# A change to a kernel

A Trainium2 kernel in raw Bass. Each change is traced through the code before it is run; then its result is given, and at the end why.

## The inputs

From the reference program:

~~~python
kernel_name = 'mk_hybrid_d1_jaxref_r8_fc5d6f'
~~~

The reference program's inputs, by name, type and shape:

~~~text
L0_attn_a_x: float32 [1, 2048, 128]
L0_attn_a_adaptive_scale: float32 [16]
L0_attn_a_Wq: float32 [1024, 128]
L0_attn_a_bq: float32 [1024]
L0_attn_a_Wk: float32 [1024, 128]
L0_attn_a_bk: float32 [1024]
L0_attn_a_Wv: float32 [1024, 128]
L0_attn_a_bv: float32 [1024]
L0_attn_a_Wo: float32 [128, 1024]
L0_attn_a_bo: float32 [128]
L0_attn_a_gamma: float32 [128]
L0_attn_a_beta: float32 [128]
L0_attn_b_w_aq: float32 [128, 8, 128]
L0_attn_b_w_ak: float32 [128, 8, 128]
L0_attn_b_w_av: float32 [128, 8, 128]
L0_attn_b_w_ao: float32 [8, 128, 128]
L0_ffn_W1: float32 [128, 512]
L0_ffn_b1: float32 [512]
L0_ffn_W2: float32 [512, 128]
L0_ffn_b2: float32 [128]
~~~

## The kernel

This version passes the check below. Parts that the changes do not touch are left out, as marked.

~~~python
from contextlib import ExitStack
import numpy as np
import concourse.bass as bass
from concourse import mybir
F32 = mybir.dt.float32
F32R = mybir.dt.float32r
F16 = mybir.dt.float16
I32 = mybir.dt.int32
ALU = mybir.AluOpType
ACT = mybir.ActivationFunctionType
X_AXIS = mybir.AxisListType.X
P = 128
T = 2048
D = 128
TILES = T // P
BLK = 512
BLOCKS = T // BLK
BT = BLK // P
# ... lines 19 to 25 left out
SLOTS_A = 4
LAG_A = 3
PR_SLOTS = 3
HEAD_STEPS = (0, 4)
# ... lines 30 to 36 left out
HB, DB = 8, 128
V1B_AT = 2
V2B_AT = V1B_AT + DB
VB = V2B_AT + DB
# ... lines 41 to 45 left out
SLOTS_B = 4
PR_SLOTS_B = 3
INTER = 512
CH = INTER // P
SETTLE = [("y", 0), ("y", 1), ("y", 2), ("x", 0), ("x", 1), ("y", 3), ("x", 2), ("x", 3)]
SLOTS_LN = 8
# ... lines 52 to 57 stand in the diff
def ring_items_a(ul, step, first, last):
    hs, qb = divmod(ul, BLOCKS)
# ... lines 60 to 69 left out
    if not (last and hs == 1) and qb < 3 and step in HEAD_STEPS:
        part = HEAD_STEPS.index(step)
# ... lines 72 to 85 left out
        for step, words in enumerate(steps):
# ... lines 87 to 106 left out
    for item in ITEMS_OF_PLAN_B[qb, step]:
# ... lines 108 to 110 left out
        if item[0] in ("turned", "output") and first and ul == 0:
# ... lines 112 to 120 left out
    return sum(len(items_of(ul, s, False, last)) for ul in range(units) for s in range(steps_of(ul)))
# ... lines 122 to 135 left out
    for it in range(ITER_A):
        for ul in range(UNITS_A):
# ... lines 138 to 149 left out
PLACES_B = [(it, ul, step) for it in range(ITER_B) for ul in range(UNITS_B) for step in range(steps_b(ul % BLOCKS))]
def number_items_b():
    items_at, rows_of, values_of, n = {}, {0: ROWS_LEAD_B, 1: LEAD_B - 1}, {0: VALUES_AT[BLOCKS - 1]}, LEAD_B
    for g, (it, ul, step) in enumerate(PLACES_B):
        items_at[g] = []
        for item in ring_items_b(ul, step, it == 0, it == ITER_B - 1):
# ... lines 156 to 162 left out
ITEMS_B, ROWS_OF_B, VALUES_OF_B, END_B = number_items_b()
# ... lines 164 to 169 left out
def projects_before(g, delay):
    if g < delay:
        return []
    it, ul, step = PLACES_B[g - delay]
    return [(it * 2 + ul // BLOCKS, n, item[1]) for n, item in ITEMS_B[g - delay] if item[0] == "project"]
def build(nc, x, adaptive_scale, Wq, bq, Wk, bk, Wv, bv, Wo, bo, gamma, beta,
          w_aq, w_ak, w_av, w_ao, W1, b1, W2, b2, rope_cos, rope_sin, out):
    ctx = ExitStack()
    with ctx:
        def sb(name, shape, dt=F32):
            return ctx.enter_context(nc.sbuf_tensor(name, shape, dt))
        def pb(name, shape):
            return ctx.enter_context(nc.psum_tensor(name, shape, F32))
        def sem(name):
            return ctx.enter_context(nc.semaphore(name))
        X = sb("X", [P, TILES, D])
        XN = sb("XN", [P, TILES, D])
        XNT = sb("XNT", [P, T])
        VP = sb("VP", [P, 2, TILES, VCOL], F16)
        PAB = sb("PAB", [P, TILES * VB])
        PBUF = sb("PBUF", [P, 3 * 2 * BLK])
        WHB = sb("WHB", [P, HB, 3 * DB], F16)
# ... lines 192 to 202 stand in the diff
        PR = sb("PR", [P, 2, 2 * BLK])
        VF = sb("VF", [P, 2, BLK])
        F = sb("F", [P, 2, BLK])
        HS = sb("HS", [P, BLOCKS, BLK], F16)
        LS = sb("LS", [P, BLOCKS, BLK], F16)
# ... lines 208 to 217 left out
        exp_scale = sb("exp_scale", [P, HA])
        lifts = sb("lifts", [P, HA])
# ... lines 220 to 226 stand in the diff
        bo_b = sb("bo_b", [P, D])
# ... lines 228 to 234 stand in the diff
        std = sb("std", [P, SLOTS_LN, BT])
        rstd = sb("rstd", [P, SLOTS_LN, BT])
# ... lines 237 to 240 left out
        ones_f = sb("ones_f", [P, P])
# ... lines 242 to 261 left out
        QKB = SHARED[:, HA * WCOL:HA * WCOL + HA]
# ... lines 263 to 265 left out
        XH, XL = XNT[:, 0:T // 2].bitcast(F16), XNT[:, T // 2:T].bitcast(F16)
# ... lines 267 to 272 left out
        PA = PAB[:, 0:half_ab].bitcast(F16).rearrange("p (s q) -> p s q", s=SLOTS_A)
        PB = PAB[:, half_ab:2 * half_ab].bitcast(F16).rearrange("p (s q) -> p s q", s=SLOTS_A)
# ... lines 275 to 279 left out
        PAH = PBUF[:, 0:2 * BLK].bitcast(F16).rearrange("p (s q) -> p s q", s=SLOTS_B)
        PAL = PBUF[:, 2 * BLK:4 * BLK].bitcast(F16).rearrange("p (s q) -> p s q", s=SLOTS_B)
        SWAP = PR[:, 1, :].rearrange("p (s q) -> p s q", s=2)
        HSF = HS[:, :, :].rearrange("p a q -> p (a q)").bitcast(F32).rearrange("p (s q) -> p s q", s=2)
        F_LEAD = [F[:, 0, :], F[:, 1, :], VF[:, 0, :], VF[:, 1, :]]
# ... lines 285 to 291 stand in the diff
        OO = pb("OO", [P, 2 * BLK])
        O = [OO[:, 0:BLK], OO[:, BLK:2 * BLK]]
        RING3 = [RING[0], RING[1], O[1]]
        QUARTER = [ST[i // 2][:, (i % 2) * BLK:(i % 2 + 1) * BLK] for i in range(4)]
        SB = [QUARTER[0], QUARTER[1]]
# ... lines 297 to 302 stand in the diff
        c_in = sem("c_in")
# ... lines 304 to 309 stand in the diff
        wb_high = sem("wb_high")
# ... lines 311 to 324 left out
        xn_ready = sem("xn_ready")
        xnt_put = sem("xnt_put")
        xnt_ready = sem("xnt_ready")
# ... lines 328 to 342 left out
        xh_ready = sem("xh_ready")
# ... lines 344 to 350 left out
        a2_ready = sem("a2_ready")
# ... lines 352 to 358 stand in the diff
        class Phase:
            pass
        def phase(n):
            s = Phase()
            s.ring_put = sem(f"ring_put_{n}")
            s.ring_taken = sem(f"ring_taken_{n}")
# ... lines 365 to 374 left out
        sa, sbb = phase("a"), phase("b")
        def wait(eng, s, value):
            if not isinstance(value, int) or value > 0:
                eng.wait_ge(s, value)
        def move_queries(eng, hs, blk):
            q = slice(blk * BLK, (blk + 1) * BLK)
            high, low = HS[:, blk, :], LS[:, blk, :]
# ... lines 382 to 384 left out
        def move_keys(eng, hs, blk, moved):
            q = slice(blk * BLK, (blk + 1) * BLK)
            high, low = HS[:, blk, :], LS[:, blk, :]
# ... lines 388 to 392 left out
        def _(sp):
            xin = x[0].rearrange("(t p) c -> p t c", p=P)
            for b in range(BLOCKS):
                sp.dma_start(X[:, b * BT:(b + 1) * BT, :], xin[:, b * BT:(b + 1) * BT, :]).then_inc(x_in[b], 16)
            sp.dma_start(wqk_raw[0:DA, :, :], Wq.rearrange("(h d) c -> d h c", d=DA)).then_inc(w_in, 16)
            sp.dma_start(wqk_raw[DA:P, :, :], Wk.rearrange("(h d) c -> d h c", d=DA)).then_inc(w_in, 16)
            sp.dma_start(braw[:, 0:DA], bq.rearrange("(h d) -> h d", d=DA)).then_inc(w_in, 16)
            sp.dma_start(braw[:, DA:P], bk.rearrange("(h d) -> h d", d=DA)).then_inc(w_in, 16)
            sp.dma_start(sraw, adaptive_scale.partition_broadcast(P)).then_inc(w_in, 16)
            sp.dma_start(wv_raw, Wv.rearrange("(j p) c -> p j c", p=P)).then_inc(vw_in, 16)
            sp.dma_start(wo_raw, Wo.rearrange("p (j c) -> p j c", c=P)).then_inc(vw_in, 16)
            sp.dma_start(bv_col[:, :], bv.rearrange("(j p) -> p j", p=P), allow_slow_non_contiguous=True
# ... lines 405 to 413 stand in the diff
            sp.dma_start(WQKB[:, :, 1, :], w_ak).then_inc(bweights, 16)
            sp.dma_start(WVB, w_av).then_inc(bweights, 16)
            sp.wait_ge(sa.ring_taken, 1)
            move_queries(sp, 0, 0)
            for blk in range(2, BLOCKS):
                sp.wait_ge(sa.ring_taken, blk + 1)
# ... lines 420 to 422 left out
            for g in range(ITER_A * G_A):
                head = g // STEPS_A // BLOCKS
                for n, item in ITEMS_A[g]:
                    if item[0] == "project":
                        sp.wait_ge(sa.ring_taken, n + 1)
                        wait(sp, sa.scores, head * BLOCKS * STEPS_A)
                        move_keys(sp, (head + 1) % 2, item[1], parts_moved)
                        move_queries(sp, (head + 1) % 2, item[1])
            wait(sp, sa.ring_taken, END_A)
            sp.dma_start(COS, rope_cos).then_inc(bweights, 16)
            sp.dma_start(SIN, rope_sin).then_inc(bweights, 16)
            sp.dma_start(WAO, w_ao.rearrange("h d m -> d h m")).then_inc(bweights, 16)
            oout = out[0].rearrange("(t p) c -> p t c", p=P)
            for b in range(BLOCKS):
                wait(sp, x_ready, BLOCKS + b + 1)
                sp.dma_start(oout[:, b * BT:(b + 1) * BT, :], X[:, b * BT:(b + 1) * BT, :]).then_inc(out_done, 16)
            wait(sp, out_done, 16 * BLOCKS)
        @block.gpsimd
        def _(pool):
            tick = [0]
            def link(ins):
                tick[0] += 1
                ins.then_inc(pchain, 1)
                pool.wait_ge(pchain, tick[0])
# ... lines 447 to 489 left out
            def scale_weights_b(head):
# ... lines 491 to 495 left out
                pool.tensor_tensor(wb_tmp[:, head % 2, 2 * DB:3 * DB], WVB[:, head, :],
                                   b_up[:, at:at + 1].broadcast_to((P, DB)), ALU.mult).then_inc(wb_put, 1)
# ... lines 498 to 511 left out
            def add_b2(r, b):
                pool.wait_ge(xn_ready, (1 + 2 * r) * BLOCKS + b + 1)
                a = X[:, b * BT:(b + 1) * BT, :]
                pool.tensor_tensor(a, a, b2_b[:, :].unsqueeze(1).broadcast_to((P, BT, D)), ALU.add).then_inc(xb2, 1)
            half = DB // 2
            pool.wait_ge(wb_low, 1)
            for part, src in enumerate((WHB, WLB)):
# ... lines 519 to 526 stand in the diff
            def low_b(hs, j, index, f):
                q = slice(j // 2 * BLK, (j // 2 + 1) * BLK)
                high, low = ((QH16, QL16), (KH16, KL16))[j % 2]
                pool.wait_ge(sbb.high_ready, index + 1)
                pool.tensor_tensor(low[hs][:, q], f, high[hs][:, q], ALU.subtract
# ... lines 532 to 538 left out
            pool.wait_ge(x_ready, BLOCKS)
            pool.memset(VBS[:, :, :, 0:V1B_AT], 1.0).then_inc(ones_set, 1)
            for g, (it, ul, step) in enumerate(PLACES_B):
                c0 = max(0, step - BT * (ul % BLOCKS)) * P
                pool.wait_ge(sbb.exps, g + 1)
                wait(pool, sbb.pv, g - SLOTS_B + 1)
                pool.tensor_tensor(PAL[:, g % SLOTS_B, c0:BLK], PRB[g % PR_SLOTS_B][:, c0:BLK],
                                   PAH[:, g % SLOTS_B, c0:BLK], ALU.subtract).then_inc(p_low_ready_b, 1)
                prepared = it * 2 + ul // BLOCKS + 2
                if prepared < HB and (ul % BLOCKS, step) == (2, 7):
                    scale_weights_b(prepared)
                if prepared < HB and (ul % BLOCKS, step) == (3, 0):
                    low_weights_b(prepared)
                for head, n, j in projects_before(g, 1):
# ... lines 553 to 560 stand in the diff
                act.wait_ge(var_ready, n + 1)
                slot = n % SLOTS_LN
                act.activation(std[:, slot, :], meanvar[:, slot, :, 1], ACT.Sqrt, bias=eps[:, :]
                               ).then_inc(std_ready, 1)
            def transposed_block(n, bank):
                act.wait_ge(xnt_put, n + 1)
                b = n % BLOCKS
                act.activation(XNT[:, b * BLK:(b + 1) * BLK], bank, ACT.Copy).then_inc(xnt_ready, 1)
            def normalise(n, b, src, signal):
                slot = n % SLOTS_LN
                act.wait_ge(shift_ready, n + 1)
                for i in range(BT):
                    ins = act.activation(XN[:, b * BT + i, :], src[:, b * BT + i, :], ACT.Identity,
                                         bias=shift[:, slot, i:i + 1], scale=rstd[:, slot, i:i + 1])
# ... lines 575 to 582 left out
            for half in range(2):
                act.activation(PAB[:, half * 8 * P:(half + 1) * 8 * P].rearrange("p (h c) -> p h c", c=P),
                               wqk_raw[:, half * 8:half * 8 + 8, :], ACT.Square, scale=16.0).then_inc(squared, 1)
# ... lines 586 to 588 left out
            def high_block(n, bank):
                act.wait_ge(xnt_put, n + 1)
                q = slice(n % BLOCKS * BLK, (n % BLOCKS + 1) * BLK)
                act.activation(XH[:, q], bank[:, :], ACT.Copy).then_inc(xh_ready, 1)
# ... lines 593 to 598 left out
            for b in range(2):
                high_block(2 + b, O[b])
                act.wait_ge(sa.ring_taken, b + 1)
                move_keys(act, 0, b, keys_lead)
            act.wait_ge(vscale_ready, 2)
            for i in range(2):
                act.wait_ge(wt_put, 4 + i + 1)
                act.activation(WH[:, i * 8:(i + 1) * 8, WV_AT:WCOL], QUARTER[i].rearrange("p (a c) -> p a c", c=DA),
                               ACT.Copy, scale=vup[:, 0:1]).then_inc(wv_high, 1)
            for i in range(2):
                act.wait_ge(wt_put, 6 + i + 1)
                act.activation(WoT[:, i * 4:i * 4 + 4, :], QUARTER[2 + i].rearrange("p (a c) -> p a c", c=P),
                               ACT.Copy, scale=vdown[:, 0:1]).then_inc(wt_act, 1)
            act.wait_ge(bweights, 48)
# ... lines 613 to 618 stand in the diff
                act.wait_ge(sa.scores, g + 1)
                head = u // BLOCKS
                scale = exp_scale[:, head:head + 1]
                act.activation(PRA[g % PR_SLOTS], ST[step % 2][:, :], ACT.Exp, scale=scale)
# ... lines 623 to 634 stand in the diff
            def high_weights_b(head):
                act.wait_ge(wb_put, head + 1)
                act.activation(WHB[:, head, :], wb_tmp[:, head % 2, :], ACT.Copy).then_inc(wb_high, 1)
# ... lines 638 to 653 left out
            transposed_block(BLOCKS, O[0][:, :])
            deviations(BLOCKS + 6)
# ... lines 656 to 662 stand in the diff
            normalise_settled(7)
            relus(0, 1)
            transposed_block(BLOCKS + 3, O[0][:, :])
# ... lines 666 to 672 left out
            def high_part_b(hs, j, index, scores_before, f):
                act.wait_ge(sbb.rope_summed, index + 1)
                wait(act, sbb.scores, scores_before)
                q = slice(j // 2 * BLK, (j // 2 + 1) * BLK)
                high = (QH16, KH16)[j % 2]
                act.activation(high[hs][:, q], f, ACT.Copy).then_inc(sbb.high_ready, 1)
            def values_high_b(hs, part, bank, item):
                act.wait_ge(sbb.ring_put, item + 1)
                act.activation(VBS[:, hs, part * BT:(part + 1) * BT, V1B_AT:V2B_AT],
                               bank[:, :].rearrange("p (t c) -> p t c", c=DB), ACT.Copy).then_inc(vb_high, 1)
# ... lines 683 to 708 left out
            for g, (it, ul, step) in enumerate(PLACES_B):
# ... lines 710 to 712 left out
                scale = exp_scale_b[:, head:head + 1]
                wait(act, p_low_ready_b, g - PR_SLOTS_B + 1)
                act.wait_ge(sbb.scores, g + 1)
                act.activation(PRB[g % PR_SLOTS_B][:, c0:BLK], SB[g % 2][:, c0:BLK], ACT.Exp, scale=scale)
                wait(act, sbb.pv, g - SLOTS_B + 1)
                act.activation(PAH[:, g % SLOTS_B, c0:BLK], SB[g % 2][:, c0:BLK], ACT.Exp, scale=scale
                               ).then_inc(sbb.exps, 1)
# ... lines 720 to 725 stand in the diff
                    for b in range(2):
                        deviations(4 * BLOCKS + b)
                for phead, n, j in projects_before(g, 3):
                    high_part_b((phead + 1) % 2, j, (phead + 1) * 2 * BLOCKS + j, phead * (G_B // 2),
# ... lines 730 to 736 stand in the diff
            relus(1, 1)
            for b in range(2, BLOCKS):
# ... lines 739 to 741 left out
        def _(dve):
            tick = [0]
            def link(ins):
                ins.then_inc(chain, 1)
                tick[0] += 1
                dve.wait_ge(chain, tick[0])
# ... lines 748 to 835 left out
            def low_block(count, b, bank):
                dve.wait_ge(xh_ready, count)
                q = slice(b * BLK, (b + 1) * BLK)
                dve.tensor_tensor(XL[:, q], bank[:, :], XH[:, q], ALU.subtract).then_inc(xnt_ready, 1)
# ... lines 840 to 847 left out
            def take_projected_a(head, blk, bank, item):
# ... lines 849 to 852 left out
                bias = QKB[:, head:head + 1]
# ... lines 854 to 871 left out
            def take_max_a(bank, item, i, unit):
                dve.wait_ge(sa.ring_put, item + 1)
                dve.reduce_max(maxes[:, i // BLOCKS, i % BLOCKS:i % BLOCKS + 1], bank[:, :], X_AXIS
                               ).then_inc(sa.ring_taken, 1)
                if i == 15:
                    dve.wait_ge(sa.ring_taken, item + 1)
# ... lines 878 to 880 left out
            def take_rows(s, bank, item, dst, lift):
                dve.wait_ge(s.ring_put, item + 1)
                rows = bank[0:BT, 0:P].unsqueeze(1).broadcast_to((BT, BT, P))
                dve.scalar_tensor_tensor(dst.rearrange("p (a c) -> p a c", c=P), rows, lift, rowmask[:, :, :],
                                         ALU.add, ALU.mult).then_inc(s.ring_taken, 1)
            def take_turned(s, bank, item):
                dve.wait_ge(s.ring_put, item + 1)
                dve.tensor_copy(AT[:, :], bank[:, :]).then_inc(s.ring_taken, 1)
            def take_turned_b(bank, item, head):
                dve.wait_ge(sbb.ring_put, item + 1)
                at = 2 * HB + head
                dve.tensor_scalar(AT[:, :], bank[:, :], b_down[:, at:at + 1], None, ALU.mult
                                  ).then_inc(sbb.ring_taken, 1)
            def sum_squares_b(i):
# ... lines 895 to 905 stand in the diff
                if part == 0:
                    link(dve.tensor_scalar(b_exp[:, :].bitcast(I32), b_bound[:, :].bitcast(I32), 1, 0x7F800000,
                                           ALU.arith_shift_right, ALU.bitwise_and))
                elif part == 1:
                    dve.tensor_scalar(b_up[:, :].bitcast(I32), b_exp[:, :].bitcast(I32), -1.0, float(199 << 23),
# ... lines 911 to 914 left out
                else:
# ... lines 916 to 919 left out
                    dve.scalar_tensor_tensor(lifts_b[:, :], up[:, :, 0], LIFT_B * DB, up[:, :, 1], ALU.mult,
                                             ALU.mult).then_inc(b_scaled, 1)
            def take_output(s, bank, item, acc, qb):
                dve.wait_ge(s.ring_put, item + 1)
                a = acc[:, qb * BT:(qb + 1) * BT, :]
                dve.tensor_tensor(a, a, bank[:, :].rearrange("p (a c) -> p a c", c=D),
                                  ALU.add).then_inc(s.ring_taken, 1)
# ... lines 927 to 948 left out
            for c in range(BLOCKS):
# ... lines 950 to 952 left out
                if c == 1:
                    dve.wait_ge(c_in, 64)
                    dve.wait_ge(bo_put, 1)
                    dve.tensor_tensor(bo_b[:, :], bo_b[:, :], QUARTER[2][:, 0:D], ALU.add).then_inc(bo_ready, 1)
            take_rows(sa, RING3[ROWS_LEAD % 3], ROWS_LEAD, QH16[0][0:BT, 0:BLK], lifts[0:BT, 0:1])
            for half in range(2):
                n = VALUES_LEAD[half]
                take_values_a(0, half, RING3[n % 3], n)
                for i in (2 * half, 2 * half + 1):
                    n = MAX_LEAD[i]
                    take_max_a(RING3[n % 3], n, i, 1)
            dve.wait_ge(xbo, 2)
            for g in range(ITER_A * G_A):
                u, step = divmod(g, STEPS_A)
# ... lines 967 to 974 stand in the diff
                    bank = RING3[n % 3]
# ... lines 976 to 991 left out
            def settle(*places):
                for i in places:
# ... lines 994 to 998 left out
                    else:
                        dve.wait_ge(sa.ring_taken, END_A if b == 3 else END_A - 2)
# ... lines 1001 to 1012 left out
            take_output(sa, RING3[(END_A - 1) % 3], END_A - 1, XN, BLOCKS - 1)
            settle(5)
            scale_and_shift(BLOCKS + 4)
# ... lines 1016 to 1029 stand in the diff
                s, r = j % 2, bank
                q = slice(j // 2 * BLK, (j // 2 + 1) * BLK)
                half = DB // 2
                dve.tensor_tensor(F[:, s, :], r[:, :], COS[:, q], ALU.mult)
                dve.tensor_tensor(SWAP[0:half, s, :], r[half:P, :], SIN[0:half, q], ALU.mult)
                dve.tensor_tensor(SWAP[half:P, s, :], r[0:half, :], SIN[half:P, q], ALU.mult
                                  ).then_inc(sbb.ring_taken, 1)
# ... lines 1037 to 1047 left out
            def take_values_b(hs, part, bank, item, count):
                dve.wait_ge(vb_high, count)
                v = VBS[:, hs, part * BT:(part + 1) * BT, :]
                dve.tensor_tensor(v[:, :, V2B_AT:VB], bank[:, :].rearrange("p (t c) -> p t c", c=DB),
                                  v[:, :, V1B_AT:V2B_AT], ALU.subtract).then_inc(sbb.ring_taken, 1)
            def settle_ffn(b):
                take_ffn(0, b)
                dve.wait_ge(x_ready, b + 1)
# ... lines 1056 to 1058 left out
            def take_block_b(b):
                for i in range(2):
# ... lines 1061 to 1063 left out
                    wait(dve, sbb.operands_ready, j - 3)
                    dve.tensor_tensor(F_LEAD[j % 4], RING3B[item % 3][:, :], COS[:, q], ALU.mult
                                      ).then_inc(sbb.ring_taken, 1)
                    dve.wait_ge(sbb.ring_put, item + 2)
                    dve.tensor_tensor(SWAP_LEAD[j % 4], RING3B[(item + 1) % 3][:, :], SIN[:, q], ALU.mult
                                      ).then_inc(sbb.ring_taken, 1)
            def take_lead_values(part):
# ... lines 1071 to 1077 stand in the diff
            take_block_b(0)
            low_block(BLOCKS + 2, 1, TURN_B[1])
            settle_ffn(3)
            low_block(BLOCKS + 3, 2, TURN_B[2])
# ... lines 1082 to 1093 left out
            for i, (qt, c) in enumerate(max_items_b(1)):
                n = ROWS_LEAD_B + 1 + i
                take_max(sbb, RING3B[n % 3], n, qt, c, BLK if c < 1 else (qt + 1) * P, 2, i == 2 * BT - 1, 1)
            take_rows(sbb, RING3B[(LEAD_B - 1) % 3], LEAD_B - 1, MROW[0:BT, 1, :], lifts_b[0:BT, 0:1])
            def last_ln(b):
                dve.wait_ge(var_ready, 4 * BLOCKS + b)
# ... lines 1100 to 1110 stand in the diff
                    last_ln(place - 1)
                if place in (5, 6):
# ... lines 1113 to 1115 left out
                for n, item in ITEMS_B[g]:
# ... lines 1117 to 1134 left out
                    else:
                        take_output(sbb, bank, n, X, (qb - 1) % BLOCKS)
            n = END_B
            dve.wait_ge(sbb.ring_taken, n)
            last_ln(2)
            normalise_b(UNITS_B - 1, ITER_B * G_B)
# ... lines 1141 to 1150 stand in the diff
            def turn_block(n, b, bank):
                for i in range(BT):
                    ins = pe.transpose(bank[:, i * P:(i + 1) * P], XN[:, b * BT + i, :], ident[:, :])
                ins.then_inc(xnt_put, 1)
# ... lines 1155 to 1157 left out
            for i in range(8):
                if i == 4:
                    for b in range(2):
                        pe.wait_ge(xn_ready, b + 1)
# ... lines 1162 to 1202 left out
            def max_a(unit, i, item):
# ... lines 1204 to 1210 left out
                pe.matmul(RING3[item % 3][:, :], QL16[head % 2][:, at:at + P], KH16[head % 2][:, c * BLK:(c + 1) * BLK],
                          start=True, stop=True).then_inc(sa.ring_put, 1)
            def rows_a(item, unit):
                claim_a(item)
                pe.wait_ge(sa.max_ready, unit + 1)
# ... lines 1216 to 1223 stand in the diff
                pe.wait_ge(s.max_ready, unit + 1)
                pe.transpose(bank[0:BT, 0:P], negmax[:, :], ident[:, :]).then_inc(s.ring_put, 1)
# ... lines 1226 to 1232 left out
            def output(s, bank, item, w, turned_item):
                claim(s, item)
                pe.wait_ge(s.ring_taken, turned_item + 1)
# ... lines 1236 to 1239 left out
            for blk in range(2):
                pe.wait_ge(xnt_ready, blk + 1)
                project_a(blk, blk, 0)
                pe.wait_ge(xn_ready, 2 + blk + 1)
                turn_block(2 + blk, 2 + blk, O[blk])
            pe.wait_ge(xnt_ready, BLOCKS)
# ... lines 1246 to 1266 left out
            def pv_a(g, j):
# ... lines 1268 to 1274 left out
                for qt in range(BT):
                    at = j * BLK + qt * P
                    high, low = PA[:, step % SLOTS_A, at:at + P], PB[:, step % SLOTS_A, at:at + P]
# ... lines 1278 to 1330 left out
            for g in range(ITER_A * G_A):
# ... lines 1332 to 1347 left out
                if g >= LAG_A:
                    if step == LAG_A and qb == 0:
                        pe.wait_ge(sa.ring_taken, last_values_item(head) + 1)
# ... lines 1351 to 1360 left out
            turned_a(END_A - 2, BLOCKS - 1, ITER_A * UNITS_A)
# ... lines 1362 to 1370 stand in the diff
                    hidden_part(r, b, j)
            def turn_x(n):
                pe.wait_ge(xn_ready, n + 1)
                wait(pe, xnt_ready, n)
# ... lines 1375 to 1387 stand in the diff
            turn_x(6)
            hidden(0, 1)
            ffn_out(0, 0)
# ... lines 1391 to 1394 left out
            def project_b(j, bank, item, head):
# ... lines 1396 to 1401 left out
                pe.matmul(bank[:, :], WHB[:, head, w], XL[:, q], start=False, stop=True).then_inc(sbb.ring_put, 1)
# ... lines 1403 to 1423 left out
            def turn_x_b(b):
                pe.wait_ge(xn_ready, 2 * BLOCKS + b + 1)
                turn_block(2 * BLOCKS + b, b, TURN_B[b])
            def project_lead(b):
                pe.wait_ge(xnt_ready, 2 * BLOCKS + b + 1)
                q = slice(b * BLK, (b + 1) * BLK)
                for i in range(2):
# ... lines 1431 to 1434 left out
                    high, low = swapped_b[:, 0, i, :], swapped_b[:, 1, i, :]
                    pe.matmul(bank[:, :], high, XH[:, q], start=True, stop=False)
                    pe.matmul(bank[:, :], low, XH[:, q], start=False, stop=False)
                    pe.matmul(bank[:, :], high, XL[:, q], start=False, stop=True).then_inc(sbb.ring_put, 1)
            def values_lead(part):
                n = VALUES_AT[part]
# ... lines 1441 to 1447 stand in the diff
            ffn_out(0, 3)
# ... lines 1449 to 1462 left out
            def scores_b(g):
                it, ul, step = PLACES_B[g]
                hs, qb = divmod(ul, BLOCKS)
                if step == 0:
                    pe.wait_ge(sbb.ring_taken, ROWS_OF_B[it * UNITS_B + ul] + 1)
                wait(pe, sbb.exps, g - 1)
# ... lines 1469 to 1481 left out
            def pv_b(g, half):
                it, ul, step = PLACES_B[g]
# ... lines 1484 to 1490 left out
                for qt in range(max(2 * half, step - BT * qb), 2 * half + 2):
# ... lines 1492 to 1496 left out
                    high, low = PAH[:, g % SLOTS_B, tile], PAL[:, g % SLOTS_B, tile]
# ... lines 1498 to 1534 left out
            for g, (it, ul, step) in enumerate(PLACES_B):
# ... lines 1536 to 1555 left out
                for n, item in early[2:] + items[len(early):]:
                    ring_item_b(n, item, it, ul)
            for g in range(len(PLACES_B) - LAG_B, len(PLACES_B)):
                for half in range(2):
# ... lines 1560 to 1565 stand in the diff
            output(sbb, RING3B[(n + 1) % 3], n + 1, WAO[:, HB - 1, :], n)
            hidden_part(1, 0, 2)
            pe.wait_ge(sbb.ring_taken, n + 2)
# ... lines 1569 to 1581 stand in the diff
    freqs = np.power(np.float32(10000.0), -np.arange(half, dtype=np.float32) / np.float32(half)).astype(np.float32)
    radians = np.arange(T, dtype=np.float32)[None, :] * freqs[:, None]
    cos, sin = np.cos(radians), np.sin(radians)
    return (np.concatenate([cos, cos]).astype(np.float32), np.concatenate([-sin, sin]).astype(np.float32))
# ... lines 1586 to 1603 left out
~~~

## The check

Each version is built for the chip and then run in the instruction-level simulator with its race detector on. The run must end, and the outputs must be finite and agree with the reference within bounds. A version can fail by a data race, a semaphore race, a deadlock, NaN or inf, wrong values, a read of memory that it has not written, or a refusal by the build. The simulator fills memory that was never written with NaN and refuses most reads of bytes that still belong to an earlier tile.

## Change 1, to the kernel above

~~~diff
--- before.py
+++ after.py
@@ -52,6 +52,9 @@
 LIFT = float(np.log(2.0 ** 8))
 ROW_UNIT = 2.0 ** 15
 LIFT_B = float(np.log(2.0 ** 4))
+FW1 = 3 * HB
+FW2 = 3 * HB + 1
+SCALES_B = 3 * HB + 2
 def steps_b(qb):
     return BT * (qb + 1)
 G_B = 2 * sum(steps_b(q) for q in range(BLOCKS))
@@ -192,11 +195,11 @@
         WLB = sb("WLB", [P, HB, 3 * DB], F16)
         wb_tmp = sb("wb_tmp", [P, 2, 3 * DB])
         swapped_b = sb("swapped_b", [P, 2, 2, DB], F16)
-        b_sums = sb("b_sums", [P, 3 * HB])
-        b_bound = sb("b_bound", [P, 3 * HB])
-        b_exp = sb("b_exp", [P, 3 * HB])
-        b_up = sb("b_up", [P, 3 * HB])
-        b_down = sb("b_down", [P, 3 * HB])
+        b_sums = sb("b_sums", [P, SCALES_B])
+        b_bound = sb("b_bound", [P, SCALES_B])
+        b_exp = sb("b_exp", [P, SCALES_B])
+        b_up = sb("b_up", [P, SCALES_B])
+        b_down = sb("b_down", [P, SCALES_B])
         exp_scale_b = sb("exp_scale_b", [P, HB])
         lifts_b = sb("lifts_b", [P, HB])
         RAW = sb("RAW", [P, 4 * HA * DA])
@@ -220,7 +223,14 @@
         AT = sb("AT", [P, BLK])
         AB = sb("AB", [P, BT, DB])
         SHARED = sb("SHARED", [P, max(HA * WCOL + HA + 8 * D + T, 2 * T + HB * D)])
-        W1s = sb("W1s", [P, INTER])
+        W1B1 = sb("W1B1", [P, INTER + CH])
+        W1s, b1c = W1B1[:, 0:INTER], W1B1[:, INTER:INTER + CH]
+        fw_squares = sb("fw_squares", [P, 2, INTER + CH])
+        W1H = sb("W1H", [P, INTER], F16)
+        W1L = sb("W1L", [P, INTER], F16)
+        W2H = sb("W2H", [P, CH, D], F16)
+        W2L = sb("W2L", [P, CH, D], F16)
+        fw_back = sb("fw_back", [P, 1])
         W2s = sb("W2s", [P, CH, D])
         ident = sb("ident", [P, P])
         rowmask = sb("rowmask", [BT, BT, P])
@@ -228,7 +238,6 @@
         gamma_b = sb("gamma_b", [P, D])
         beta_b = sb("beta_b", [P, D])
         b2_b = sb("b2_b", [P, D])
-        b1c = sb("b1c", [P, CH])
         eps = sb("eps", [P, 1])
         stats = sb("stats", [P, BT, 6])
         meanvar = sb("meanvar", [P, SLOTS_LN, BT, 2])
@@ -285,7 +294,8 @@
         SWAP_LEAD = [SWAP[:, 0, :], SWAP[:, 1, :], HSF[:, 0, :], HSF[:, 1, :]]
         HID = [VP[:, :, :, :].rearrange("p a t c -> p (a t c)")[:, 0:2 * CH * BLK].bitcast(F32),
                PAB[:, 0:CH * BLK]]
-        HID = [h.rearrange("p (j q) -> p j q", j=CH) for h in HID]
+        HID = [h.bitcast(F16).rearrange("p (a j q) -> p a j q", a=2, j=CH) for h in HID]
+        HIDF = PAB[:, CH * BLK:2 * CH * BLK].rearrange("p (j q) -> p j q", j=CH)
         mask_raw = F[:, 0, 0:2 * P].rearrange("p (a c) -> p a c", a=2)
         ST = [pb(f"ST{i}", [P, 2 * BLK]) for i in range(2)]
         RING = [pb(f"RING{i}", [P, BLK]) for i in range(2)]
@@ -297,6 +307,7 @@
         OB = [(O[0], QUARTER[2]), (O[1], QUARTER[2])]
         TURN_B = [O[0], QUARTER[0], QUARTER[1], O[0]]
         RING3B = [RING[0], RING[1], QUARTER[3]]
+        TURN_LAST = [O[0], RING3B[END_B % 3]]
         x_in = [sem(f"x_in{b}") for b in range(BLOCKS)]
         w_in = sem("w_in")
         vw_in = sem("vw_in")
@@ -304,6 +315,12 @@
         fw_in = sem("fw_in")
         consts = sem("consts")
         b_squared = sem("b_squared")
+        fw_scaled = sem("fw_scaled")
+        fw_high = sem("fw_high")
+        fw_low = sem("fw_low")
+        hid_high = sem("hid_high")
+        hid_full = sem("hid_full")
+        hid_low = sem("hid_low")
         b_summed = sem("b_summed")
         b_scaled = sem("b_scaled")
         wb_put = sem("wb_put")
@@ -352,7 +369,6 @@
         xbo = sem("xbo")
         bweights = sem("bweights")
         hid_put = sem("hid_put")
-        hid_ready = sem("hid_ready")
         ffn_put = sem("ffn_put")
         x_ready = sem("x_ready")
         out_done = sem("out_done")
@@ -405,9 +421,9 @@
                          ).then_inc(vw_in, 16)
             for dst, src in ((bo_b, bo), (gamma_b, gamma), (beta_b, beta), (b2_b, b2)):
                 sp.dma_start(dst[:, :], src.partition_broadcast(P)).then_inc(c_in, 16)
-            sp.dma_start(b1c[:, :], b1.rearrange("(j p) -> p j", p=P), allow_slow_non_contiguous=True
+            sp.dma_start(b1c, b1.rearrange("(j p) -> p j", p=P), allow_slow_non_contiguous=True
                          ).then_inc(fw_in, 16)
-            sp.dma_start(W1s[:, :], W1).then_inc(fw_in, 16)
+            sp.dma_start(W1s, W1).then_inc(fw_in, 16)
             sp.dma_start(W2s[:, :, :], W2.rearrange("(j p) n -> p j n", p=P)).then_inc(fw_in, 16)
             wait(sp, wt_put, 8)
             sp.dma_start(WQKB[:, :, 0, :], w_aq).then_inc(bweights, 16)
@@ -519,8 +535,21 @@
                 two = src[:, 0, 0:2 * DB].rearrange("p (a c) -> p a c", c=DB)
                 pool.tensor_copy(swapped_b[:, part, :, 0:half], two[:, :, half:DB])
                 pool.tensor_copy(swapped_b[:, part, :, half:DB], two[:, :, 0:half]).then_inc(swapped_ready, 1)
-            for b in range(BLOCKS):
-                add_b2(0, b)
+            def low_hidden(r, b):
+                for j in range(CH):
+                    n = (r * BLOCKS + b) * CH + j
+                    pool.wait_ge(hid_high, n + 1)
+                    pool.wait_ge(hid_full, n + 1)
+                    pool.tensor_tensor(HID[b % 2][:, 1, j, :], HIDF[:, j, :], HID[b % 2][:, 0, j, :], ALU.subtract
+                                       ).then_inc(hid_low, 1)
+            add_b2(0, 0)
+            add_b2(0, 1)
+            low_hidden(0, 0)
+            add_b2(0, 2)
+            low_hidden(0, 1)
+            add_b2(0, 3)
+            low_hidden(0, 2)
+            low_hidden(0, 3)
             def rope_sum_b(j, item, f, swap):
                 pool.wait_ge(sbb.ring_taken, item + 1)
                 pool.tensor_tensor(f, f, swap, ALU.add).then_inc(sbb.rope_summed, 1)
@@ -553,8 +582,14 @@
                     rope_sum_b(j, n, F[:, j % 2, :], SWAP[:, j % 2, :])
                 for head, n, j in projects_before(g, 4):
                     low_b((head + 1) % 2, j, (head + 1) * 2 * BLOCKS + j, F[:, j % 2, :])
-            for b in range(BLOCKS):
-                add_b2(1, b)
+            add_b2(1, 0)
+            add_b2(1, 1)
+            low_hidden(1, 0)
+            add_b2(1, 2)
+            low_hidden(1, 1)
+            add_b2(1, 3)
+            low_hidden(1, 2)
+            low_hidden(1, 3)
         @block.scalar
         def _(act):
             def deviations(n):
@@ -613,6 +648,10 @@
             for i in range(3):
                 part = slice(i * 8 * DB, (i + 1) * 8 * DB)
                 act.activation(PBUF[:, part], RAW[:, part], ACT.Square, scale=float(np.sqrt(D))).then_inc(b_squared, 1)
+            act.wait_ge(fw_in, 48)
+            act.activation(fw_squares[:, 0, :], W1B1[:, :], ACT.Square, scale=float(np.sqrt(D))).then_inc(b_squared, 1)
+            act.activation(fw_squares[:, 1, 0:CH * D], W2s[:, :, :].rearrange("p j c -> p (j c)"), ACT.Square,
+                           scale=float(np.sqrt(D))).then_inc(b_squared, 1)
             for g in range(ITER_A * G_A):
                 u, step = divmod(g, STEPS_A)
                 wait(act, p_low_ready, g - PR_SLOTS + 1)
@@ -623,12 +662,15 @@
                 wait(act, sa.pv, g - SLOTS_A + 1)
                 act.activation(PA[:, step % SLOTS_A, :], ST[step % 2][:, :], ACT.Exp, scale=scale
                                ).then_inc(sa.exps, 1)
+                if (u, step) == (5, 0):
+                    act.wait_ge(b_scaled, 1)
+                    act.activation(W2H[:, :, :], W2s[:, :, :], ACT.Copy, scale=b_up[:, FW2:FW2 + 1]).then_inc(fw_high, 1)
             def relu(r, b, j):
                 n = (r * BLOCKS + b) * CH + j
                 act.wait_ge(hid_put, n + 1)
                 wait(act, ffn_put, r * BLOCKS + b - 1)
-                act.activation(HID[b % 2][:, j, :], QUARTER[j], ACT.Relu, bias=b1c[:, j:j + 1]
-                               ).then_inc(hid_ready, 1)
+                act.activation(HID[b % 2][:, 0, j, :], QUARTER[j], ACT.Relu, bias=b1c[:, j:j + 1]
+                               ).then_inc(hid_high, 1)
             def relus(r, b):
                 for j in range(CH):
                     relu(r, b, j)
@@ -656,7 +698,7 @@
             normalise_settled(5)
             normalise_settled(6)
             transposed_block(BLOCKS + 1, O[0][:, :])
-            act.wait_ge(fw_in, 48)
+            act.wait_ge(fw_scaled, 1)
             relus(0, 0)
             deviations(BLOCKS + 7)
             transposed_block(BLOCKS + 2, O[0][:, :])
@@ -720,6 +762,9 @@
                 for n, item in ITEMS_B[g]:
                     if item[0] == "values":
                         values_high_b(1 - hs, item[1], RING3B[n % 3], n)
+                if (it, ul, step) == (0, 6, 1):
+                    act.wait_ge(fw_scaled, 1)
+                    act.activation(W1H[:, :], W1s, ACT.Copy).then_inc(fw_high, 1)
                 if head + 2 < HB and (qb, step) == (2, 10):
                     high_weights_b(head + 2)
                 if g == len(PLACES_B) - TILES + 3:
@@ -730,7 +775,7 @@
                                 F[:, j % 2, :])
             def last_block(b):
                 act.wait_ge(xnt_put, 3 * BLOCKS + b - 1)
-                act.activation(XNT[:, b * BLK:(b + 1) * BLK], O[0][:, :], ACT.Copy).then_inc(xnt_ready, 1)
+                act.activation(XH[:, b * BLK:(b + 1) * BLK], TURN_LAST[b - 2][:, :], ACT.Copy).then_inc(xh_ready, 1)
             deviations(4 * BLOCKS + 2)
             relus(1, 0)
             deviations(4 * BLOCKS + 3)
@@ -895,11 +940,26 @@
                 dve.wait_ge(b_squared, i + 1)
                 src = PBUF[:, i * 8 * DB:(i + 1) * 8 * DB].rearrange("p (h c) -> p h c", c=DB)
                 dve.tensor_reduce(b_sums[:, i * 8:(i + 1) * 8], src, X_AXIS, ALU.add).then_inc(b_summed, 1)
+            def sum_squares_fw(i):
+                dve.wait_ge(b_squared, 4 + i)
+                dve.tensor_reduce(b_sums[:, FW1 + i:FW1 + i + 1], fw_squares[:, i, 0:INTER + CH * (1 - i)], X_AXIS,
+                                  ALU.add).then_inc(b_summed, 1)
+            def scale_fw():
+                dve.wait_ge(b_scaled, 1)
+                dve.tensor_tensor(fw_back[:, :], b_down[:, FW1:FW1 + 1], b_down[:, FW2:FW2 + 1], ALU.mult)
+                dve.tensor_scalar(W1B1[:, :], W1B1[:, :], b_up[:, FW1:FW1 + 1], None, ALU.mult).then_inc(fw_scaled, 1)
+            def split_w2():
+                dve.wait_ge(fw_high, 1)
+                dve.scalar_tensor_tensor(W2L[:, :, :], W2s[:, :, :], b_up[:, FW2:FW2 + 1], W2H[:, :, :], ALU.mult,
+                                         ALU.subtract).then_inc(fw_low, 1)
+            def split_w1():
+                dve.wait_ge(fw_high, 2)
+                dve.tensor_tensor(W1L[:, :], W1s, W1H[:, :], ALU.subtract).then_inc(fw_low, 1)
             def bound_heads_b(bank, item):
                 dve.wait_ge(sa.ring_put, item + 1)
                 qk = 2 * HB
                 dve.tensor_scalar(b_bound[:, 0:qk], bank[:, 0:qk], 4.0, 1e35, ALU.max, ALU.min)
-                dve.tensor_scalar(b_bound[:, qk:3 * HB], bank[:, qk:3 * HB], 1e-30, 1e35, ALU.max, ALU.min
+                dve.tensor_scalar(b_bound[:, qk:SCALES_B], bank[:, qk:SCALES_B], 1e-30, 1e35, ALU.max, ALU.min
                                   ).then_inc(sa.ring_taken, 1)
                 dve.wait_ge(sa.ring_taken, item + 1)
             def scale_heads_b(part):
@@ -967,8 +1027,14 @@
                 head, qb = divmod(u, BLOCKS)
                 if step == LAG_A and u:
                     normalise_a((u - 1) % UNITS_A, u)
+                if u == 2 and step in (3, 4):
+                    sum_squares_fw(step - 3)
                 if u == 2 and step in (5, 6, 7):
                     sum_squares_b(step - 5)
+                if (u, step) == (4, 4):
+                    scale_fw()
+                if (u, step) == (5, 4):
+                    split_w2()
                 if u == 3 and step >= 4:
                     scale_heads_b(step - 4)
                 for n, item in ITEMS_A[g]:
@@ -1016,14 +1082,23 @@
             settle(6)
             scale_and_shift(BLOCKS + 5)
             scale_and_shift(BLOCKS + 6)
+            def relu_full(r, b, j):
+                n = (r * BLOCKS + b) * CH + j
+                dve.wait_ge(hid_put, n + 1)
+                wait(dve, hid_low, n - CH + 1)
+                dve.tensor_scalar(HIDF[:, j, :], QUARTER[j], b1c[:, j:j + 1], 0.0, ALU.add, ALU.max
+                                  ).then_inc(hid_full, 1)
+            for j in range(CH):
+                relu_full(0, 0, j)
             settle(7)
             scale_and_shift(BLOCKS + 7)
+            for j in range(CH):
+                relu_full(0, 1, j)
             def take_ffn(r, b):
                 dve.wait_ge(xb2, r * BLOCKS + b + 1)
                 dve.wait_ge(ffn_put, r * BLOCKS + b + 1)
-                a = X[:, b * BT:(b + 1) * BT, :]
-                dve.tensor_tensor(a, a, O[1][:, :].rearrange("p (a c) -> p a c", c=D), ALU.add
-                                  ).then_inc(x_ready, 1)
+                a = X[:, b * BT:(b + 1) * BT, :].rearrange("p a c -> p (a c)")
+                dve.scalar_tensor_tensor(a, O[1][:, :], fw_back[:, 0:1], a, ALU.mult, ALU.add).then_inc(x_ready, 1)
             def take_projected_b(j, bank, item, index):
                 dve.wait_ge(sbb.ring_put, item + 1)
                 wait(dve, sbb.operands_ready, index - 1)
@@ -1071,7 +1146,11 @@
                 n = VALUES_AT[part]
                 take_values_b(0, part, RING3B[n % 3], n, part + 1)
             settle_ffn(0)
+            for j in range(CH):
+                relu_full(0, 2, j)
             settle_ffn(1)
+            for j in range(CH):
+                relu_full(0, 3, j)
             low_block(BLOCKS + 1, 0, TURN_B[0])
             settle_ffn(2)
             dve.wait_ge(bweights, 16 * 6)
@@ -1100,11 +1179,15 @@
                 statistics(4 * BLOCKS + b, b, X)
             def take_settled(b, bank, item):
                 dve.wait_ge(sbb.ring_put, item + 1)
-                dve.tensor_copy(XNT[:, b * BLK:(b + 1) * BLK], bank[:, :]).then_inc(sbb.ring_taken, 1)
+                q = slice(b * BLK, (b + 1) * BLK)
+                link(dve.tensor_copy(XH[:, q], bank[:, :]))
+                dve.tensor_tensor(XL[:, q], bank[:, :], XH[:, q], ALU.subtract).then_inc(sbb.ring_taken, 1)
             for g, (it, ul, step) in enumerate(PLACES_B):
                 hs, qb = divmod(ul, BLOCKS)
                 head = it * 2 + hs
                 place = g - (len(PLACES_B) - TILES)
+                if (it, ul, step) == (0, 6, 4):
+                    split_w1()
                 if place == 1:
                     dve.wait_ge(sbb.ring_taken, output_of_last_head_b(1) + 1)
                 if place in (1, 2):
@@ -1141,10 +1224,24 @@
             take_turned_b(RING3B[n % 3], n, HB - 1)
             normalise(4 * BLOCKS + 2, 2)
             take_output(sbb, RING3B[(n + 1) % 3], n + 1, X, BLOCKS - 1)
+            for j in range(2):
+                relu_full(1, 0, j)
             dve.wait_ge(sbb.ring_taken, n + 2)
             last_ln(3)
+            for j in range(2, CH):
+                relu_full(1, 0, j)
             normalise(4 * BLOCKS + 3, 3)
-            for b in range(BLOCKS):
+            for j in range(CH):
+                relu_full(1, 1, j)
+            low_block(2 * BLOCKS + 1, 2, TURN_LAST[0])
+            take_ffn(1, 0)
+            low_block(2 * BLOCKS + 2, 3, TURN_LAST[1])
+            for j in range(CH):
+                relu_full(1, 2, j)
+            take_ffn(1, 1)
+            for j in range(CH):
+                relu_full(1, 3, j)
+            for b in range(2, BLOCKS):
                 take_ffn(1, b)
         @block.tensor
         def _(pe):
@@ -1216,8 +1313,8 @@
                 pe.transpose(RING3[item % 3][0:BT, 0:P], negmax[:, :], ident[:, :]).then_inc(sa.ring_put, 1)
             def total_b(item):
                 claim_a(item)
-                pe.wait_ge(b_summed, 3)
-                pe.matmul(RING3[item % 3][:, 0:3 * HB], ones_f[:, :], b_sums[:, :], start=True, stop=True
+                pe.wait_ge(b_summed, 5)
+                pe.matmul(RING3[item % 3][:, 0:SCALES_B], ones_f[:, :], b_sums[:, :], start=True, stop=True
                           ).then_inc(sa.ring_put, 1)
             def rows(s, bank, item, unit):
                 claim(s, item)
@@ -1362,9 +1459,15 @@
             output_a(END_A - 1, END_A - 2, ITER_A - 1)
             pe.wait_ge(sa.ring_taken, END_A)
             def hidden_part(r, b, j):
-                wait(pe, hid_ready, (r * BLOCKS + b - 1) * CH + j + 1)
-                pe.matmul(QUARTER[j], W1s[:, j * P:(j + 1) * P], XNT[:, b * BLK:(b + 1) * BLK], start=True,
-                          stop=True).then_inc(hid_put, 1)
+                wait(pe, hid_high, (r * BLOCKS + b - 1) * CH + j + 1)
+                wait(pe, hid_full, (r * BLOCKS + b - 1) * CH + j + 1)
+                part, q = slice(j * P, (j + 1) * P), slice(b * BLK, (b + 1) * BLK)
+                if r == 0:
+                    pe.matmul(QUARTER[j], W1s[:, part], XNT[:, q], start=True, stop=True).then_inc(hid_put, 1)
+                else:
+                    pe.matmul(QUARTER[j], W1H[:, part], XH[:, q], start=True, stop=False)
+                    pe.matmul(QUARTER[j], W1L[:, part], XH[:, q], start=False, stop=False)
+                    pe.matmul(QUARTER[j], W1H[:, part], XL[:, q], start=False, stop=True).then_inc(hid_put, 1)
             def hidden(r, b):
                 pe.wait_ge(xnt_ready, BLOCKS + b + 1 if r == 0 else 3 * BLOCKS + b - 1)
                 for j in range(CH):
@@ -1375,13 +1478,17 @@
                 turn_block(n, n % BLOCKS, O[0])
             def ffn_out(r, b):
                 wait(pe, x_ready, r * BLOCKS + b)
-                pe.wait_ge(hid_ready, (r * BLOCKS + b + 1) * CH)
+                pe.wait_ge(hid_low, (r * BLOCKS + b + 1) * CH)
                 for i in range(BT):
+                    o = O[1][:, i * D:(i + 1) * D]
                     for j in range(CH):
-                        ins = pe.matmul(O[1][:, i * D:(i + 1) * D], HID[b % 2][:, j, i * P:(i + 1) * P],
-                                        W2s[:, j, :], start=(j == 0), stop=(j == CH - 1))
+                        high, low = (HID[b % 2][:, a, j, i * P:(i + 1) * P] for a in range(2))
+                        pe.matmul(o, high, W2H[:, j, :], start=(j == 0), stop=False)
+                        pe.matmul(o, high, W2L[:, j, :], start=False, stop=False)
+                        ins = pe.matmul(o, low, W2H[:, j, :], start=False, stop=(j == CH - 1))
                 ins.then_inc(ffn_put, 1)
-            pe.wait_ge(fw_in, 48)
+            pe.wait_ge(fw_scaled, 1)
+            pe.wait_ge(fw_low, 1)
             turn_x(4)
             turn_x(5)
             hidden(0, 0)
@@ -1441,7 +1548,8 @@
                 values_b(part, RING3B[n % 3], n, 0)
             turn_x(8)
             ffn_out(0, 2)
-            pe.wait_ge(hid_ready, BLOCKS * CH)
+            pe.wait_ge(hid_high, BLOCKS * CH)
+            pe.wait_ge(hid_full, BLOCKS * CH)
             pe.wait_ge(swapped_ready, 2)
             project_lead(0)
             turn_x_b(1)
@@ -1560,6 +1668,7 @@
                     pv_b(g, half)
             n = END_B
             pe.wait_ge(sbb.ring_taken, settled_item_b(1) + 1)
+            pe.wait_ge(fw_low, 2)
             hidden_part(1, 0, 0)
             turned(sbb, RING3B[n % 3], n, AB, ITER_B * UNITS_B)
             hidden_part(1, 0, 1)
@@ -1569,13 +1678,15 @@
             hidden_part(1, 0, 3)
             for j in range(CH):
                 hidden_part(1, 1, j)
+            pe.wait_ge(xn_ready, 3 * BLOCKS + 3)
+            turn_block(3 * BLOCKS + 2, 2, TURN_LAST[0])
             ffn_out(1, 0)
-            for b in range(2, BLOCKS):
-                pe.wait_ge(xn_ready, 3 * BLOCKS + b + 1)
-                wait(pe, xnt_ready, 3 * BLOCKS + b - 2)
-                turn_block(3 * BLOCKS + b, b, O[0])
-                hidden(1, b)
-                ffn_out(1, b - 1)
+            pe.wait_ge(xn_ready, 3 * BLOCKS + 4)
+            turn_block(3 * BLOCKS + 3, 3, TURN_LAST[1])
+            hidden(1, 2)
+            ffn_out(1, 1)
+            hidden(1, 3)
+            ffn_out(1, 2)
             ffn_out(1, 3)
 def rope_tables():
     half = DB // 2
~~~

### Trace

1. The hunks, in order.
   - Constants: FW1=24, FW2=25, SCALES_B=26.
   - SBUF: the b_* tables grow to 26 columns. New are W1B1 (516 fp32, with W1s and b1c as views), fw_squares, W1H/W1L/W2H/W2L (1 KiB each) and fw_back.
   - Views: HID becomes fp16 high/low over the same bytes. HIDF is PAB[2048:4096]. TURN_LAST is O[0] and RING3B[END_B%3].
   - Semaphores: six added, hid_ready removed.
   - SP: destinations renamed.
   - Pool: low_hidden interleaved with add_b2.
   - ACT: two squares, W2H, W1H, relu into the high half, last_block into XH.
   - DVE: sums, scaling, splits, relu_full, take_ffn with fw_back, take_settled and low_block into XH/XL.
   - PE: 26 totals, three-term matmuls, a new tail order.

2. Scales. The squares raise b_squared to 4 and 5 after `act.wait_ge(fw_in, 48)`. `dve.wait_ge(b_squared, 4 + i)` asks for 4 and 5. The slice `0:INTER + CH * (1 - i)` is 516 then 512 wide, exactly what was written. b_summed reaches 5 at u=2 step 7, and total_b asks for 5. All 26 bank columns are matmul output, and bound_heads_b reads 16:26. b_up and the first scaling steps use `[:, :]`, so columns 24 and 25 are covered there; the b_down lines are left out.

3. Does the in-place scaling of W1B1 overtake the square that reads it? DVE waited b_squared 4 at u=2, and scale_fw runs at (4,4). Its b_down/b_up come from earlier DVE work, and `dve.wait_ge(b_scaled, 1)` covers that same-engine read. ACT's W2H also waits b_scaled, which DVE produces in u=3, without needing ACT at (5,0).

4. A same-engine read-after-write on DVE can be unsafe without a wait or an explicit drain, by the Trainium skill's VectorE page. It waits `hid_put`, which PE raises only after `pe.wait_ge(fw_scaled, 1)`, so the order arrives through PE. fw_back precedes that increment on a FIFO engine, and take_ffn waits ffn_put. take_settled reads XH right after writing it, but its copy sits inside `link(...)`, which waits. split_w1 waits fw_high 2, raised by ACT after fw_scaled.

5. Memory under HIDF. PB occupies PAB's second half if half_ab is 2048, as four fp16 slots of 1024 give. The first relu_full waits hid_put 1, which PE issues after the last pv_a. The total is 4096 of PAB's 4128 words. VBS has 2·16·258 fp16, exactly PAB's size; its definition is left out. Its memset waits x_ready 4, which needs ffn_out(0,3), which waits hid_low 16, so HIDF's last reader is done. In round 1 hid_put 17 follows the pv_b matmuls on PE, whose matmuls finish in program order.

6. Reuse of HIDF: n=0..3 wait nothing. n=4 waits hid_low 1, n=16 waits 13, n=31 waits 28, each the previous use of that j. HID high for block b waits ffn_put of b−2. The pool's low half follows hid_high. ffn_out needs `(r * BLOCKS + b + 1) * CH` of hid_low, which implies both halves.

7. Deadlock, round 0. DVE stops at relu_full(0,0,0) for hid_put 1. That needs transposed_block(4) and the two turns; normalise_settled(6) needs scale_and_shift(BLOCKS+6), already issued. PE's hidden(0,1) needs hid_full 1..4, which precede settle(7). relu_full(0,1,j) needs hid_low 1..4; the pool gives them after xn_ready 5 and 6. settle_ffn(0) follows relu_full(0,1), so hidden(0,2) finds hid_full 5..8. settle_ffn(1) comes after relu_full(0,2), so hidden(0,3) is served whichever side of ffn_out(0,1) it has in the omitted lines. PE then waits hid_full 16, which relu_full(0,3) gives before low_block.

8. Deadlock, tail. hidden(1,1) needs hid_full 17..20, which DVE gives around last_ln(3). turn_block 14 needs xn_ready 15, from normalise(4·BLOCKS+2). The xh_ready counts 9 and 10 match `low_block(2 * BLOCKS + 1` and `+ 2`. xnt_ready becomes 13 and 14, the values of hidden(1,2) and hidden(1,3). hidden(1,2) needs hid_full 21..24, issued before low_block(9). take_ffn(1,0) needs ffn_out(1,0), which PE issues before hidden(1,2). hidden(1,3) needs hid_full 25..28, ahead of take_ffn(1,1). The pool's add_b2(1,2) waits xn_ready 15, already reached. No cycle appears.

9. TURN_LAST[1] reuses item END_B's bank; `pe.wait_ge(sbb.ring_taken, n + 2)` frees it. If END_B%3 were 2, that bank would be QUARTER[3], still holding hidden(1,1,3). END_B's numbering is left out. The wait for n+2 ahead of `hidden_part(1, 0, 3)` fits item n+1 in QUARTER[3], which makes END_B%3 equal 1 and the bank RING[1].

10. Do relu on ACT and relu_full on DVE meet in QUARTER[j]? Both wait only `hid_put, n + 1` for it, and neither waits for the other. The Trainium skill's PSUM page says that ScalarE and VectorE on one bank and quadrant at once raise PSUM_COLLISION, reads against reads included. This is a real hazard on silicon. Both accesses only read, so no bytes depend on their order. Elsewhere DVE's second read of a bank follows ACT's for data (`dve.wait_ge(xh_ready, count)`), which shows nothing about reader pairs. The listed check is a simulator's race detector; nothing printed settles whether it counts two readers. The suspicion remains open. PE's next write to the bank waits both hid_high and hid_full.

11. Numbers and operands. b1 is scaled with W1, and relu commutes with the positive power of two. fw_back undoes both scales. Each FFN group has one start, and finishes before the next start in that bank. High·low plus low·high terms leave about 2^-22 relative. The three-term matmuls pair fp16 with fp16; the pool touches SBUF only. SBUF grows by about 8 KiB; the total cannot be formed from the lines shown.

12. Every wait traced has a producer, and buffer reuse is ordered by `hid_low` or through PE. The riskiest new access is HIDF over PAB, closed by `wait(dve, hid_low, n - CH + 1)` and the PE order behind hid_put. What remains is the pair of unordered bank readers in step 10, a conflict (B) if the detector counts reads. The forecast leans to a pass, with that reservation.

Verdict before the run: it passes the check (chance of passing: 60 in 100).

### Result

The version failed with a data race.

~~~text
PsumBankConflict: PSUM bank conflict (core 0): Activation READ(ST0) and the earlier DVE READ(ST0) both use PSUM bank 0, partitions 0-31, and nothing orders them: the earlier instruction is DVE instruction #1710 and engine Activation is only synchronized with DVE instructions through #1709.
Prior Instruction I-11756 : DVE TensorScalarPtr wait:S[hid_put]>=1 out=[dt.float32@PAB_set+2048:[[4128, 128], [1, 512]]] in=[dt.float32@ST0_set:[[1024, 128], [1, 512]], dt.float32@W1B1_set+512:[[516, 128], [1, 1]], 0] op0=AluOpType.add reverse0=False op1=AluOpType.max reverse1=False apply_transpose=False is_tensor_scalar_addr=False is_scalar_tensor_tensor=False is_tensor_tensor_scan=False negate_second_output=False  update:S[hid_full]++1
Current Instruction I-6230 : ACT Activation wait:S[hid_put]>=1 out=[dt.float16@VP_set:[[4160, 128], [1, 512]]] in=[dt.float32@ST0_set:[[1024, 128], [1, 512]], dt.float32@W1B1_set+512:[[516, 128], [1, 1]], 1, 0] func=ActivationFunctionType.Relu  update:S[hid_high]++1
  Fil
~~~

## Trying a fix

Step 10 found this pair. `Activation READ(ST0)` is relu(0,0,0) and `DVE READ(ST0)`, instruction #1710, is relu_full(0,0,0); both carry only `wait:S[hid_put]>=1`, and Activation is synchronized with DVE only through #1709. ACT must read first: DVE's low_block likely waits for a high block ACT makes after relus(1, 2).

~~~diff
--- before.py
+++ after.py
@@ -1085,5 +1085,5 @@
             def relu_full(r, b, j):
                 n = (r * BLOCKS + b) * CH + j
-                dve.wait_ge(hid_put, n + 1)
+                dve.wait_ge(hid_high, n + 1)
                 wait(dve, hid_low, n - CH + 1)
                 dve.tensor_scalar(HIDF[:, j, :], QUARTER[j], b1c[:, j:j + 1], 0.0, ALU.add, ALU.max
~~~

hid_high n+1 is raised by the ACT read of the same QUARTER[j], itself after hid_put n+1, so every pair of readers is ordered and PE's order still reaches DVE. No count or space changes. The new risk is a cycle: DVE stops at relu_full(0, 2, j) and relu_full(0, 3, j) until ACT's relus, whose place among left-out lines is unseen. Printed parts of round 0 and the tail show none. A second hidden fault stays possible. Chance of passing: 77 in 100.

The patched version passed the check.

The run confirms that `dve.wait_ge(hid_high, n + 1)` orders the readers and that no cycle forms with the left-out lines; the patched version was not run on a chip. The patch cures the fault. It gives up the overlap of ACT and DVE on one `QUARTER[j]`, and DVE now also waits for whatever ACT does before its relu of that bank; reads of different banks may still overlap. That ACT must read first rested on a guess at where ACT's last high block stands; the reverse order was not run.

## Why change 1 failed

The deciding rule is on the Trainium skill's PSUM page: ScalarE and VectorE may not be in one bank and quadrant at once, reads against reads included. It was measured on trn2 with status 1004, and colliding readers mostly got wrong data. Before the change ACT's relu was the only reader of `QUARTER[j]` in this stage, and PE waited `hid_ready` before rewriting it. On silicon the collision arises when the two reads overlap.

The trace in hindsight. Step 10 had the pair, the bank and the page's rule, then left it open: "Both accesses only read, so no bytes depend on their order." That contradicts the rule just cited, since colliding reads mostly return wrong data. With `hid_put, n + 1` as the only common wait, the pair was a fault on the chip whatever the detector counted, so it deserved more weight before the run.

Step 12 then weighed an unordered pair as a reservation and named HIDF over PAB as the riskiest new access. The two readers of `QUARTER[j]` were riskier, and no line ordered the reported pair. The patched version leaves HIDF's place and its `wait(dve, hid_low, n - CH + 1)` as they were, and passes.

The trace's numbers stand on a recount: about 8 KiB of SBUF growth per partition (8268 bytes), `hid_low` 1, 13 and 28, and `xn_ready` 15.

To carry over. When a change gives a PSUM bank a second reader on another engine, look for a wait, direct or through another engine, that orders the two reads: on trn2 ScalarE and VectorE reads of one bank and quadrant collide when they overlap in time, although neither writes.
